# A change to a kernel

A Trainium2 kernel in raw Bass. Each change is traced through the code before it is run; then its result is given, and at the end why.

## The inputs

From the reference program:

~~~python
kernel_name = 'mk_flamingo_gated_d2_seqx_r8_8e7300'
~~~

The reference program's inputs, by name, type and shape:

~~~text
x: float32 [64, 64, 128]
ctx_1024: float32 [64, 64, 128]
g_xattn: float32 [2]
g_ffn: float32 [2]
L0_xattn_Wq: float32 [128, 128]
L0_xattn_bq: float32 [128]
L0_xattn_Wk: float32 [128, 128]
L0_xattn_bk: float32 [128]
L0_xattn_Wv: float32 [128, 128]
L0_xattn_bv: float32 [128]
L0_xattn_Wff: float32 [128, 128]
L0_xattn_bff: float32 [128]
L0_ffn_W_up: float32 [64, 1024]
L0_ffn_A_up: float32 [64, 64, 32]
L0_ffn_B_up: float32 [64, 64, 32]
L0_ffn_scale_up: float32 [1]
L0_ffn_bias_up: float32 [4096]
L0_ffn_W_down: float32 [64, 4096]
L0_ffn_A_down: float32 [64, 32, 64]
L0_ffn_B_down: float32 [64, 32, 64]
L0_ffn_scale_down: float32 [1]
L0_ffn_bias_down: float32 [1024]
L1_xattn_Wq: float32 [128, 128]
L1_xattn_bq: float32 [128]
L1_xattn_Wk: float32 [128, 128]
L1_xattn_bk: float32 [128]
L1_xattn_Wv: float32 [128, 128]
L1_xattn_bv: float32 [128]
L1_ffn_Wg: float32 [4, 128]
L1_ffn_bg: float32 [4]
L1_ffn_Wi: float32 [512, 128]
L1_ffn_Wo: float32 [128, 512]
L1_ffn_A: float32 [4, 4, 128]
L1_ffn_B: float32 [4, 512, 4]
~~~

## The kernel

This version passes the check below. Parts that the changes do not touch are left out, as marked.

~~~python
from contextlib import ExitStack
import concourse.bass as bass
from concourse import mybir
F32 = mybir.dt.float32
BF16 = mybir.dt.bfloat16
U32 = mybir.dt.uint32
I32 = mybir.dt.int32
ALU = mybir.AluOpType
ACT = mybir.ActivationFunctionType
AX_X = mybir.AxisListType.X
ROWS, D = 4096, 128
TILES = ROWS // 128
CHUNK = 4
W = CHUNK * D
CHUNKS = TILES // CHUNK
EXPERTS = 64
EPS = 1e-5
NEWTON = 3
KEEP_UP, KEEP_UP2, KEEP_DOWN, KEEP_DOWN2 = 24, 16, 36, 16
KEEP_TAIL = 12
SCALE = float(D) ** -0.5
HIDDEN, FC = 512, 4
LORA_E, LORA_R = 4, 4
LR = LORA_E * LORA_R
PROJ = LORA_E + LR
def spread(ap, axis, n):
    u = ap.unsqueeze(axis)
    shape = list(u.shape)
    shape[axis] = n
    return u.broadcast_to(shape)
def flamingo_kernel(nc, x_in, ctx_in, consts, gates, rows, cols, attn_w, w_up_router, w_down_router,
                    a_up, b_up, a_down, b_down, bias_up, bias_down, wi_t, wo_t, wg_a, lora_b, out):
    with ExitStack() as ctx:
        def sb(name, n, dt=F32, p=128):
            return ctx.enter_context(nc.sbuf_tensor(name, [p, n], dt))
        def sem(name):
            return ctx.enter_context(nc.semaphore(name))
        banks = ctx.enter_context(nc.psum_tensor("banks", [128, 8, 512], F32))
        x_res = sb("x_res", TILES * D)
# ... lines 40 to 49 left out
        w_att = sb("w_att", 7 * 128)
# ... lines 51 to 61 left out
        newton = sb("newton", 8 * CHUNK)
# ... lines 63 to 86 left out
        def step_buf(region, at, n, k):
            return region[:, at + (k % n) * W:at + (k % n) * W + W]
        def ctx_ring(L, k):
            return step_buf(region_h, 4096, 4, k) if L == 0 else step_buf(region_t, 2048, 4, k)
        A = region_a
# ... lines 92 to 132 left out
        H = region_h
# ... lines 134 to 165 left out
        consts_in, weights_in, small_in = sem("consts_in"), sem("weights_in"), sem("small_in")
        up_raw_in, down_raw_in, router_in = sem("up_raw_in"), sem("down_raw_in"), sem("router_in")
        lora_in, wd_in = sem("lora_in"), sem("wd_in")
        x_in_sem = [sem(f"x_in_{k}") for k in range(CHUNKS)]
# ... lines 170 to 172 left out
        att = [{n: sem(f"att{L}_{n}") for n in names} for L in range(2)]
# ... lines 174 to 193 left out
                  "o_pe y ratio_w ratio_pe ratio h").split()
        ff = {n: sem(f"ff_{n}") for n in fnames}
        stored = sem("stored")
        dve_step, pool_step = sem("dve_step"), sem("pool_step")
        block = ctx.enter_context(nc.Block())
        def here(k):
            return 0 <= k < CHUNKS
        ATT_STEPS = [range(CHUNKS + 5), range(CHUNKS + 3)]
        FF_STEPS = range(CHUNKS + 3)
        UP_CASTS = {2: (0,), 3: (1,), 4: (2,), 8: (3,), 9: (4,), 10: (5,), 11: (6,), 12: (7,)}
        UP_RESTS = {3: (0,), 4: (1,), 9: (2,), 11: (3,)}
        ATT1_EARLY = {3: 0, 6: 1}
        SPLIT = 8
        def split_cast(act, n, raw, hm, lo):
            tb, stage = ((0, 0), (1, 0), (0, 1), (0, 2), (1, 1), (1, 2), (0, 3), (1, 3))[n]
            src = raw[:, tb * 2048:(tb + 1) * 2048]
            if stage == 1:
                act.wait_ge(split_pool, tb + 1)
            if stage == 3:
                act.wait_ge(split_pool, tb + 3)
            dst, part = ((hm[tb], slice(0, 128)), (hm[tb], slice(64, 128)), (lo[tb], slice(0, 64)),
                         (lo[tb], slice(0, 64)))[stage]
            act.activation(dst[part, :], src[part, :], ACT.Copy).then_inc(split_act, 1)
        def split_rest(pool, n, raw, hm, lo):
            tb, part = n % 2, slice(0, 128) if n < 2 else slice(0, 64)
            src = raw[part, tb * 2048:(tb + 1) * 2048]
            pool.wait_ge(split_act, (1, 2, 4, 6)[n])
            pool.tensor_tensor(src, src, (hm if n < 2 else lo)[tb][part, :], ALU.subtract
                               ).then_inc(split_pool, 1)
        def x_blocks(t):
            return (x_bd(t).rearrange("p (n x g i) -> p n x g i", n=4, x=2, g=4),
                    xT[:, t * 128:(t + 1) * 128].rearrange("p (n i) -> p n i", n=4))
        def inverse_std(eng, link, scratch, n, ks, home, done, used):
            w = CHUNK * len(ks)
            m = mv[:, 16 * (n % 2):16 * (n % 2) + 2 * w].rearrange("p (t c) -> p t c", c=2)
            var, half = scratch[:, 0:w], scratch[:, 2 * CHUNK:2 * CHUNK + w]
            y = rstd[:, home:home + w]
            if used:
                eng.wait_ge(*used)
            link(eng.tensor_scalar(var, m[:, :, 1], EPS, None, ALU.add))
            link(eng.tensor_scalar(y.bitcast(I32), var.bitcast(I32), -0.5, float(0x5F3759DF), ALU.mult, ALU.add))
            for i in range(NEWTON):
                link(eng.tensor_tensor(half, y, y, ALU.mult))
                link(eng.tensor_tensor(half, half, var, ALU.mult))
                link(eng.tensor_scalar(half, half, -0.5, 1.5, ALU.mult, ALU.add))
                link(eng.tensor_tensor(y, half, y, ALU.mult))
            link(eng.tensor_tensor(half, m[:, :, 0], y, ALU.mult))
            link(eng.tensor_scalar(shift[:, home:home + w], half, -1.0, None, ALU.mult))
            eng.nop().then_inc(done, 1)
        M_ON_VECTOR = (6, 7)
        def q_out(L, k, eng):
            S = att[L]
            eng.wait_ge(S["q_pe"], k + 1)
            if k >= 2:
                eng.wait_ge(S["s_pe"], k - 1)
            if L == 0:
                eng.tensor_scalar(qT_s(L, k), banks[:, 3, :], bq[L], None, ALU.add).then_inc(S["q"], 1)
            else:
                eng.activation(qT_s(L, k), banks[:, 3, :], ACT.Identity, bias=bq[L]).then_inc(S["q"], 1)
        def linker(eng, step_sem):
            count = [0]
            def link(ins):
                count[0] += 1
                ins.then_inc(step_sem, 1)
                eng.wait_ge(step_sem, count[0])
            return link
        @block.sync
        def _(sp):
            sp.dma_start(x_res[:, 0:W].rearrange("p (t d) -> p t d", t=CHUNK),
                         x_in[0:CHUNK].rearrange("t p d -> p t d")).then_inc(x_in_sem[0], 16)
            sp.dma_start(const[:, :], consts).then_inc(consts_in, 16)
            sp.dma_start(ctx_ring(0, 0).rearrange("p (t d) -> p t d", t=CHUNK),
                         ctx_in[0:CHUNK].rearrange("t p d -> p t d")).then_inc(ctx_in_sem[0], 16)
            sp.dma_start(w_att[:, :], attn_w).then_inc(weights_in, 16)
            sp.dma_start(gate[:, :], gates.broadcast_to([128, 6])).then_inc(small_in, 16)
            sp.dma_start(row_c[:, :], rows.broadcast_to([128, 260])).then_inc(small_in, 16)
            sp.dma_start(col_c[:, :], cols).then_inc(small_in, 16)
            for k in range(1, CHUNKS):
                for i in range(k, k + 1) if k < 4 else range(4, CHUNKS) if k == 4 else ():
                    sp.dma_start(x_res[:, i * W:(i + 1) * W].rearrange("p (t d) -> p t d", t=CHUNK),
                                 x_in[i * CHUNK:(i + 1) * CHUNK].rearrange("t p d -> p t d")
                                 ).then_inc(x_in_sem[i], 16)
                if k >= 4:
                    sp.wait_ge(att[0]["u_pe"], k - 3)
                sp.dma_start(ctx_ring(0, k).rearrange("p (t d) -> p t d", t=CHUNK),
                             ctx_in[k * CHUNK:(k + 1) * CHUNK].rearrange("t p d -> p t d")
                             ).then_inc(ctx_in_sem[k % 4], 16)
                if k == 2:
                    for tb, table in enumerate((b_up, a_up)):
                        for half in range(2):
                            sp.dma_start(raw_up[64 * half:64 * half + 64, tb * 2048:tb * 2048 + 2048],
                                         table).then_inc(up_raw_in, 16)
                if k == 3:
                    sp.dma_start(wu, w_up_router).then_inc(router_in, 16)
                    for half in range(2):
                        sp.dma_start(bup[64 * half:64 * half + 64, :], bias_up).then_inc(router_in, 16)
                    sp.dma_start(bias_rows[:, :], bias_down).then_inc(router_in, 16)
            sp.wait_ge(g_pe, 32)
            for tb, table in enumerate((a_down, b_down)):
                for half in range(2):
                    sp.dma_start(raw_dn[64 * half:64 * half + 64, tb * 2048:tb * 2048 + 2048],
                                 table).then_inc(down_raw_in, 16)
            sp.wait_ge(s2_pe, TILES // 2)
            for half in range(2):
                sp.dma_start(wd_bd[64 * half:64 * half + 64, :].rearrange("p (j x e) -> p j x e", j=64, x=2)[:, :, half, :],
                             w_down_router).then_inc(wd_in, 16)
            sp.wait_ge(split_act, SPLIT + 6)
            for k in range(CHUNKS):
                if k >= 4:
                    sp.wait_ge(att[1]["u_pe"], k - 3)
                sp.dma_start(ctx_ring(1, k).rearrange("p (t d) -> p t d", t=CHUNK),
                             ctx_in[k * CHUNK:(k + 1) * CHUNK].rearrange("t p d -> p t d")
                             ).then_inc(ctx_in_sem[k % 4], 16)
                if k == 3:
                    sp.wait_ge(d1_pe, TILES)
                    sp.dma_start(wi_s, wi_t).then_inc(lora_in, 16)
                    sp.dma_start(wo_s, wo_t).then_inc(lora_in, 16)
                    sp.dma_start(wga_s, wg_a).then_inc(lora_in, 16)
                    for i in range(6):
                        sp.dma_start(lb_raw[i * LR:(i + 1) * LR, :], lora_b).then_inc(lora_in, 16)
            for k in range(CHUNKS):
                sp.wait_ge(ff["y"], k + 1)
                sp.dma_start(out[k * CHUNK:(k + 1) * CHUNK].rearrange("t p d -> p t d"),
                             x_res[:, k * W:(k + 1) * W].rearrange("p (t d) -> p t d", t=CHUNK)
                             ).then_inc(stored, 16)
            sp.wait_ge(stored, 16 * CHUNKS)
        @block.gpsimd
        def _(pool):
            link = linker(pool, pool_step)
            chains = [0]
            def rstd_chain(ks, home, done, used):
                chains[0] += 1
                pool.wait_ge(mv_ready, chains[0])
                inverse_std(pool, link, newton[:, 0:4 * CHUNK], chains[0] - 1, ks, home, done, used)
            def pair_chain(p, S, before):
                used = (S["ln"], 2 * p - 2) if p >= 2 else (before["ln"], 2 * p + 6) if before else None
                rstd_chain((2 * p, 2 * p + 1), 2 * CHUNK * (p % 2), S["stats"], used)
            def lora_factors(n):
                pick = lambda c: sel[:, c:c + 1].broadcast_to([96, HIDDEN])
                if n == 0:
                    pool.wait_ge(lora_in, 16 * 9)
                    link(pool.tensor_copy(lb_hi, lb_raw))
                elif n == 1:
                    link(pool.tensor_tensor(lb_raw, lb_raw, lb_hi, ALU.subtract))
                elif n == 2:
                    link(pool.tensor_copy(lb_mid, lb_raw))
                elif n == 3:
                    link(pool.tensor_tensor(lb_raw, lb_raw, lb_mid, ALU.subtract))
                    link(pool.tensor_tensor(lb_hi, lb_hi, pick(0), ALU.mult))
                elif n == 4:
                    link(pool.tensor_tensor(lb_mid, lb_mid, pick(1), ALU.mult))
                    link(pool.tensor_tensor(lb_part, lb_raw, pick(2), ALU.mult))
                elif n == 5:
                    link(pool.tensor_tensor(lb_part, lb_part, lb_mid, ALU.add))
                    pool.tensor_tensor(lb_part, lb_part, lb_hi, ALU.add).then_inc(ff["lb"], 1)
                    pool.wait_ge(ff["lb"], 1)
            def attention_step(L, j):
                S, before = att[L], att[0] if L else None
                if L == 0 and j == 0:
                    chains[0] += 1
                    pool.wait_ge(bias_ready, 2)
                if j % 2 == 0 and here(j + 2) and (L, j) != (1, 0):
                    pair_chain(j // 2 + 1, S, before)
                k = j
                if here(k):
                    pool.wait_ge(S["ln"], k + 1)
                    xk = x_res[:, k * W:(k + 1) * W].rearrange("p (t d) -> p t d", t=CHUNK)
                    pool.tensor_tensor(xk, xk, spread(bias_x[:, L * 128:(L + 1) * 128], 1, CHUNK),
                                       ALU.add).then_inc(S["xb"], 1)
                    pool.wait_ge(S["xb"], k + 1)
                k = j - 3
                if k in M_ON_VECTOR and L == 0:
                    chains[0] += 1
                elif here(k) and L == 0:
                    rstd_chain((k,), CHUNK * (4 + k % 2), m_stats, (m_ln, k - 1) if k >= 2 else None)
                elif L == 1 and j in (6, 7):
                    pair_chain(j - 6, ff, att[1])
                if L == 1 and 3 <= j < 9:
                    lora_factors(j - 3)
                for n in UP_RESTS.get(j, ()) if L == 0 else ():
                    split_rest(pool, n, raw_up, up_hm, up_lo)
                    pool.wait_ge(split_pool, n + 1)
            for tb in range(2):
                link(pool.memset(up_lo[tb][64:128, :], 0.0))
            pool.memset(region_r[:, :], 0.0).then_inc(tables_up, 1)
            pool.wait_ge(tables_up, 1)
# ... lines 380 to 407 left out
            for part in range(3):
                pool.wait_ge(xbd_ready if part == 0 else s2_pe, TILES)
                v = dn_part[part].rearrange("p (m x i) -> p m x i", m=64, x=2)
                link(pool.memset(v[0:64, :, 1, :], 0.0))
# ... lines 412 to 415 left out
            def ff_step(j):
                k = j - 2
                if here(k):
                    for fc in range(FC):
                        part = slice(fc * W, (fc + 1) * W)
                        pool.wait_ge(ff["h2"], FC * k + fc + 1)
                        pool.wait_ge(ff["h1"], FC * k + fc + 1)
                        if k >= 2 and fc == 0:
                            pool.wait_ge(ff["o_pe"], k - 1)
                        pool.tensor_tensor(h_s(k)[:, part], h1_s[:, part], h2_s[:, part], ALU.add).then_inc(ff["h"], 1)
                if j % 2 == 0 and here(j + 4):
                    pair_chain(j // 2 + 2, ff, att[1])
            for t in range(TILES):
                if t in (16, 24):
                    pair_chain((t - 16) // 8, att[1], att[0])
                pool.wait_ge(y_rows, t + 1)
                xt = x_res[:, t * 128:(t + 1) * 128]
                pool.tensor_tensor(xt, xt, y_r(t), ALU.add).then_inc(x2, 1)
                if t - 24 in ATT1_EARLY:
                    attention_step(1, ATT1_EARLY[t - 24])
            for j in ATT_STEPS[1]:
                if j >= len(ATT1_EARLY):
                    attention_step(1, j)
                if j == CHUNKS:
                    ff_step(0)
                if j == CHUNKS + 1:
                    ff_step(1)
            for j in FF_STEPS[2:]:
                ff_step(j)
        @block.scalar
        def _(act):
            def copy(dst, src):
                return act.activation(dst, src, ACT.Copy)
            act.wait_ge(small_in, 48)
            act.activation(tgate[:, :], gate[:, 0:4], ACT.Tanh).then_inc(gates_ready, 1)
            def normalise(dst, k, pairs, stats_sem, done_sem):
                act.wait_ge(stats_sem, k // 2 + 1 if pairs else k + 1)
                for i in range(CHUNK):
                    j = CHUNK * (k % 4 if pairs else 4 + k % 2) + i
                    ins = act.activation(dst[:, i * D:(i + 1) * D], x_res[:, k * W + i * D:k * W + (i + 1) * D],
                                         ACT.Identity, bias=shift[:, j:j + 1], scale=rstd[:, j:j + 1])
                ins.then_inc(done_sem, 1)
            def attention_step(L, j):
                S = att[L]
                if j == 0:
                    if L == 1:
                        act.wait_ge(db_pe, 32)
                    normalise(ln_s(L, 0), 0, True, S["stats"], S["ln"])
                k = j - 3
                if here(k):
                    act.wait_ge(S["pt_pe"], k + 1)
                    if k >= 2:
                        act.wait_ge(S["u_pe"], k - 1)
                    copy(pT_s(L, k), banks[:, 5, :]).then_inc(S["pt"], 1)
                k = j
                if here(k):
                    act.wait_ge(S["ctxT_pe"], k + 1)
                    if k >= 2:
                        act.wait_ge(S["k_pe"], k - 1)
                    copy(ctxT_s(L, k), banks[:, 0, :]).then_inc(S["ctxT"], 1)
                k = j - 2
                if here(k):
                    act.wait_ge(S["sm"], k + 1)
                    if k >= 2:
                        act.wait_ge(S["pt_pe"], k - 1)
                        act.wait_ge(S["x"], k - 1)
                    for i in range(CHUNK):
                        j2 = (k % 2) * CHUNK + i
                        ins = act.activation(prob_s(L, k)[:, i * D:(i + 1) * D], sm_s(L, k)[:, i * D:(i + 1) * D],
                                             ACT.Exp, bias=negm[:, j2:j2 + 1], scale=SCALE,
                                             accum_out=rsum[:, j2:j2 + 1])
                    ins.then_inc(S["prob"], 1)
                k = j - 1
                if here(k):
                    act.wait_ge(S["k_pe"], k + 1)
                    if k >= 2:
                        act.wait_ge(S["s_pe"], k - 1)
                    act.activation(kT_s(L, k), banks[:, 2, :], ACT.Identity, bias=bk[L]).then_inc(S["k"], 1)
                    if L == 1:
                        q_out(L, k, act)
                k = j - 5
                if L == 0 and here(k):
                    act.wait_ge(m_lnT_pe, k + 1)
                    copy(lnT_all[:, k * W:(k + 1) * W], banks[:, 0, :]).then_inc(m_lnT, 1)
                k = j + 1
                if here(k):
                    if k >= 2:
                        act.wait_ge(S["lnT_pe"], k - 1)
                    normalise(ln_s(L, k), k, True, S["stats"], S["ln"])
                k = j - 4
                if L == 0 and here(k):
                    if k >= 2:
                        act.wait_ge(m_lnT_pe, k - 1)
                        act.wait_ge(m_xt, k - 1)
                    normalise(mln_s(k), k, False, m_stats, m_ln)
                if L == 1 and j == CHUNKS - 1:
                    normalise(f_ln(0), 0, True, ff["stats"], ff["ln"])
                for n in UP_CASTS.get(j, ()) if L == 0 else ():
                    if n == 0:
                        act.wait_ge(up_raw_in, 64)
                    split_cast(act, n, raw_up, up_hm, up_lo)
            for j in ATT_STEPS[0]:
                attention_step(0, j)
            act.wait_ge(ru["log_pe"], 4)
            copy(logT_up.rearrange("p (q t n) -> p t q n", q=4, n=4),
# ... lines 521 to 526 left out
            def x_blocks_out(t):
                if t >= 3:
                    act.wait_ge(s1_pe, t - 2)
                if t == 2:
                    act.wait_ge(tables_up, 2)
                dst, src = x_blocks(t)
                for g in range(3):
                    for x in range(2):
                        q = (g // 2) * 2 + x
                        ins = copy(dst[32 * g:32 * g + 32, :, x, g, :], src[32 * q:32 * q + 32, :, :])
                ins.then_inc(xbd_ready, 1)
# ... lines 538 to 578 left out
            for k in range(4):
# ... lines 580 to 584 left out
                for v in range(0, 8, 2):
# ... lines 586 to 588 left out
                    copy(dst[:, 4 * v:4 * v + 4, :, :], src).then_inc(db_act, 1)
            def ff_front(j):
                k = j
                if here(k):
                    act.wait_ge(ff["lnT_pe"], k + 1)
                    if k >= 3:
                        act.wait_ge(ff["z2_pe"], FC * (k - 2))
                    copy(f_lnT(k), banks[:, 0, :]).then_inc(ff["lnT"], 1)
                k = j - 1
                if here(k):
                    act.wait_ge(ff["exp_in"], k + 1)
                    act.activation(r_exp, r_sh, ACT.Exp).then_inc(ff["exp"], 1)
                k = j + 1
                if here(k):
                    if k >= 2:
                        act.wait_ge(ff["lnT_pe"], k - 1)
                    normalise(f_ln(k), k, True, ff["stats"], ff["ln"])
            def ff_back(j):
                rest = l_rest.rearrange("p (m c) -> p m c", c=LR)
                parts = l_parts.rearrange("p (m six c) -> p m six c", m=2 * CHUNK, six=6)
                k = j - 1
                if here(k):
                    low = l_low.rearrange("p (m c) -> p m c", c=LR)
                    act.wait_ge(ff["low"], k + 1)
                    if k >= 1:
                        act.wait_ge(ff["lora_pe"], k)
                    copy(parts[:, :, 0, :], low).then_inc(ff["hi"], 1)
                    copy(parts[:, :, 2, :], low)
                    copy(parts[:, :, 4, :], low)
                    act.wait_ge(ff["rest"], 2 * k + 1)
                    copy(parts[:, :, 1, :], rest)
                    copy(parts[:, :, 3, :], rest).then_inc(ff["mid"], 1)
                k = j - 2
                if here(k):
                    for fc in range(FC):
                        act.wait_ge(ff["z1_pe"], FC * k + fc + 1)
                        if k >= 1 and fc == 0:
                            act.wait_ge(ff["h"], FC * k)
                        act.activation(h1_s[:, fc * W:(fc + 1) * W], banks[:, 4 + (FC * k + fc) % 3, :],
                                       ACT.Relu).then_inc(ff["h1"], 1)
                k = j - 1
                if here(k):
                    act.wait_ge(ff["rest"], 2 * k + 2)
                    copy(parts[:, :, 5, :], rest).then_inc(ff["parts"], 1)
                    act.wait_ge(ff["ratio_pe"], k + 1)
                    if k >= 1:
                        act.wait_ge(ff["h2"], FC * k)
                    copy(ratio_T, banks[:, 3, :]).then_inc(ff["ratio"], 1)
                    act.wait_ge(ff["lora_pe"], k + 1)
                    if k >= 2:
                        act.wait_ge(ff["z2_pe"], FC * (k - 1))
                    copy(lora_T(k), banks[0:96, 2, :].bitcast(BF16)).then_inc(ff["lora"], 1)
            for j in ATT_STEPS[1]:
                attention_step(1, j)
                if j == CHUNKS:
                    ff_front(0)
                    ff_back(0)
                if j == CHUNKS + 1:
                    ff_front(1)
            ff_back(1)
            for j in FF_STEPS[2:]:
                ff_front(j)
                ff_back(j)
        @block.vector
        def _(dve):
            link = linker(dve, dve_step)
            handed = [0]
            stats_of = []
            def half_statistics(k, place):
                for i in range(CHUNK):
                    at = 6 * (CHUNK * place + i)
                    ins = dve.bn_stats(stat[:, at:at + 6], x_res[:, k * W + i * D:k * W + (i + 1) * D])
                link(ins)
            def statistics(ks, done, count, half_done=False):
                n = handed[0]
                handed[0] += 1
                stats_of.append((done, count))
                if not half_done:
                    for place, k in enumerate(ks):
                        half_statistics(k, place)
                if n >= 2:
                    dve.wait_ge(*stats_of[n - 2])
                for i in range(CHUNK * len(ks)):
                    at = 16 * (n % 2) + 2 * i
                    ins = dve.bn_aggr(mv[:, at:at + 2], stat[:, 6 * i:6 * i + 6])
                ins.then_inc(mv_ready, 1)
                dve.wait_ge(mv_ready, n + 1)
            def stats(L, p):
                for k in (2 * p, 2 * p + 1):
                    if L == 0:
                        dve.wait_ge(x_in_sem[k], 16)
                    else:
                        dve.wait_ge(x2, CHUNK * (k + 1))
                statistics((2 * p, 2 * p + 1), att[L]["stats"], p + 1)
            def attention_step(L, j):
                S = att[L]
                if L == 0 and j == 0:
                    stats(0, 0)
                    inverse_std(dve, link, newton[:, 4 * CHUNK:8 * CHUNK], 0, (0, 1), 0, S["stats"], None)
                k = j - 5
                if L == 0 and here(k):
                    dve.wait_ge(m_ln, k + 1)
                    for i in range(CHUNK):
                        t = k * CHUNK + i
                        ins = dve.transpose(
                            xT[:, t * 128:(t + 1) * 128].rearrange("p (n b r) -> p b n r", n=4, b=4),
                            mln_s(k)[:, i * 128:(i + 1) * 128])
                    ins.then_inc(m_xt, 1)
# ... lines 697 to 712 left out
                if here(k):
                    dve.wait_ge(S["lnT_pe"], k + 1)
                    if k >= 2:
                        dve.wait_ge(S["q_pe"], k - 1)
                    dve.tensor_copy(lnT_s(L, k), banks[:, 1, :]).then_inc(S["lnT"], 1)
                k = j - 3
                if here(k):
                    dve.wait_ge(S["u_pe"], k + 1)
                    if k >= 2:
                        dve.wait_ge(S["o_pe"], k - 1)
                    dve.tensor_copy(uT_s(L, k), banks[:, 6, :]).then_inc(S["u"], 1)
                k = j - 1
                if here(k) and L == 0:
                    q_out(L, k, dve)
                if j % 2 == 0 and here(j + 2) and (L, j) != (1, 0):
                    stats(L, j // 2 + 1)
                if L == 0 and j == 0:
                    dve.wait_ge(gates_ready, 1)
                    dve.wait_ge(vff_pe, 1)
                    link(dve.tensor_tensor(bias_x[:, 0:128], banks[:, 7, 128:256], row_c[:, 0:128], ALU.add))
                    dve.tensor_scalar(w_vff[:, :], banks[:, 7, 0:128], tgate[:, 0:1], None, ALU.mult)
                    dve.tensor_scalar(wout[1], wout[1], tgate[:, 1:2], None, ALU.mult).then_inc(vff_ready, 1)
                    dve.tensor_scalar(bias_x[:, 0:128], bias_x[:, 0:128], tgate[:, 0:1], None,
                                      ALU.mult).then_inc(bias_ready, 1)
# ... lines 737 to 739 left out
                if here(k):
# ... lines 741 to 748 left out
                        ins = dve.scalar_tensor_tensor(xt, banks[:, 7, i * D:(i + 1) * D], rinv[:, i:i + 1],
                                                       xt, ALU.mult, ALU.add)
                    ins.then_inc(S["x"], 1)
                    if L == 0:
                        dve.wait_ge(S["x"], k + 1)
                        statistics((k,), m_stats, k + 1)
                        if k in M_ON_VECTOR:
                            inverse_std(dve, link, newton[:, 4 * CHUNK:8 * CHUNK], handed[0] - 1, (k,),
                                        CHUNK * (4 + k % 2), m_stats, (m_ln, 6))
                    elif j in (6, 7):
                        dve.wait_ge(S["x"], 2 * (j - 6) + 2)
                        statistics((2 * (j - 6), 2 * (j - 6) + 1), ff["stats"], j - 5)
            dve.wait_ge(small_in, 48)
            dve.tensor_copy(vff_tmp[:, 0:128], spread(bv0[:, 0], 1, 128)).then_inc(bv_ready, 1)
            dve.wait_ge(consts_in, 16)
            dve.tensor_copy(ident_b[:, :], ident).then_inc(ident_b_ready, 1)
            for j in ATT_STEPS[0]:
                attention_step(0, j)
            def route(S, lg, log_bank, oh, copies):
                dve.wait_ge(S["lgT_pe"], 1)
                link(dve.tensor_copy(lg, banks[:, log_bank, 0:256]))
# ... lines 770 to 890 left out
            def ff_front(j):
                k = j - 1
                if here(k):
                    dve.wait_ge(ff["proj_pe"], k + 1)
                    pk = proj(k).rearrange("p (t c) -> p t c", c=PROJ)
                    pp = banks[:, 1, 0:CHUNK * PROJ].rearrange("p (t c) -> p t c", c=PROJ)
                    dve.tensor_tensor(pk[:, :, 0:LORA_E], pp[:, :, 0:LORA_E],
                                      spread(row_c[:, 256:260], 1, CHUNK), ALU.add)
                    dve.tensor_copy(pk[:, :, LORA_E:PROJ], pp[:, :, LORA_E:PROJ]).then_inc(ff["proj"], 1)
                    dve.wait_ge(ff["proj"], k + 1)
                    lg = pk[:, :, 0:LORA_E]
                    low = pk[:, :, LORA_E:PROJ].rearrange("p t (e r) -> p t e r", e=LORA_E)
                    e3 = lambda ap: ap.rearrange("p (t e) -> p t e", e=LORA_E)
                    pair = lambda ap: ap.rearrange("p (t e f) -> p t e f", e=LORA_E, f=LORA_E)
                    link(dve.tensor_reduce(r_max, lg, AX_X, ALU.max))
                    dve.tensor_tensor(e3(r_sh), lg, spread(r_max, 2, LORA_E), ALU.subtract).then_inc(ff["exp_in"], 1)
                    other, own = spread(lg, 2, LORA_E), spread(lg, 3, LORA_E)
                    dve.tensor_tensor(pair(r_gt), other, own, ALU.is_gt)
                    link(dve.tensor_tensor(pair(r_eq), other, own, ALU.is_equal))
                    link(dve.tensor_tensor(pair(r_eq), pair(r_eq),
                                           spread(tri.rearrange("p (e f) -> p e f", f=LORA_E), 1, CHUNK), ALU.mult))
                    link(dve.tensor_tensor(r_gt, r_gt, r_eq, ALU.add))
                    link(dve.tensor_reduce(e3(r_rank), pair(r_gt), AX_X, ALU.add))
                    mask = r_mask.rearrange("p (t s e) -> p t s e", s=2, e=LORA_E)
                    link(dve.tensor_tensor(mask, spread(e3(r_rank), 2, 2),
                                           spread(spread(slot_id, 1, CHUNK), 3, LORA_E), ALU.is_equal))
                    if k >= 1:
                        dve.wait_ge(ff["parts"], k)
                    lo4 = l_low.rearrange("p (v t e r) -> p v t e r", v=2, t=CHUNK, e=LORA_E)
                    for s in range(2):
                        ins = dve.tensor_tensor(lo4[:, s], low, spread(mask[:, :, s, :], 3, LORA_R), ALU.mult)
                    link(ins)
                    dve.tensor_tensor(l_low[:, 64:128], l_low[:, 64:128], l_low[:, 0:64],
                                      ALU.subtract).then_inc(ff["low"], 1)
                    dve.wait_ge(ff["exp"], k + 1)
                    link(dve.tensor_tensor(e3(r_pick), mask[:, :, 1, :], e3(r_exp), ALU.mult))
                    if k >= 1:
                        dve.wait_ge(ff["ratio_pe"], k)
                    dve.tensor_reduce(r_ratio, e3(r_pick), AX_X, ALU.add).then_inc(ff["ratio_w"], 1)
                    link(dve.tensor_reduce(r_sum, e3(r_exp), AX_X, ALU.add))
                    link(dve.reciprocal(r_inv, r_sum))
                    link(dve.tensor_scalar(r_w0(k), r_inv, tgate[:, 3:4], None, ALU.mult))
            def ff_back(j):
                k = j - 1
                if here(k):
                    dve.wait_ge(ff["hi"], k + 1)
                    dve.tensor_tensor(m16(l_rest), m16(l_low), parts(0), ALU.subtract).then_inc(ff["rest"], 1)
                k = j - 3
                if here(k):
                    dve.wait_ge(ff["o_pe"], k + 1)
                    for i in range(CHUNK):
                        xt = x_res[:, k * W + i * D:k * W + (i + 1) * D]
                        ins = dve.scalar_tensor_tensor(xt, banks[:, 7, i * D:(i + 1) * D], r_w0(k)[:, i:i + 1], xt,
                                                       ALU.mult, ALU.add)
                    ins.then_inc(ff["y"], 1)
                k = j - 2
                if here(k):
                    dve.wait_ge(ff["ratio"], k + 1)
                    for fc in range(FC):
                        dve.wait_ge(ff["z2_pe"], FC * k + fc + 1)
                        if k >= 1 and fc == 0:
                            dve.wait_ge(ff["h"], FC * k)
                        dve.scalar_tensor_tensor(h2_s[:, fc * W:(fc + 1) * W], banks[:, 4 + (FC * k + fc) % 3, :],
                                                 0.0, ratio_T, ALU.max, ALU.mult).then_inc(ff["h2"], 1)
                        if here(k + 1) and fc == 0:
                            dve.wait_ge(ff["mid"], k + 2)
                            dve.tensor_tensor(m16(l_rest), m16(l_rest), parts(1), ALU.subtract
                                              ).then_inc(ff["rest"], 1)
                elif k == -1:
                    dve.wait_ge(ff["mid"], 1)
                    dve.tensor_tensor(m16(l_rest), m16(l_rest), parts(1), ALU.subtract).then_inc(ff["rest"], 1)
                if j % 2 == 0 and here(j + 4):
                    dve.wait_ge(att[1]["x"], j + 6)
                    statistics((j + 4, j + 5), ff["stats"], j // 2 + 3)
            for j in ATT_STEPS[1]:
                if j >= len(ATT1_EARLY):
                    attention_step(1, j)
                if j == CHUNKS:
                    ff_front(0)
                    ff_back(0)
                if j == CHUNKS + 1:
                    ff_front(1)
            ff_back(1)
            for j in FF_STEPS[2:]:
                ff_front(j)
                ff_back(j)
        @block.tensor
        def _(pe):
            def tiles4(fn):
                for i in range(CHUNK):
                    ins = fn(slice(i * D, (i + 1) * D))
                return ins
            def keep_clock(n, bank=7):
                for i in range(n):
                    pe.matmul(banks[:, bank, 0:128], ident_b[:, :], ident_b[:, :], start=True, stop=True)
            def transpose4(bank, src):
                return tiles4(lambda c: pe.transpose(banks[:, bank, c], src[:, c], ident))
            def router_up(k0, k1):
                if k0 == 0:
                    pe.wait_ge(router_in, 16 * 4)
                    pe.wait_ge(att[0]["k"], CHUNKS)
                pe.wait_ge(m_lnT, k1)
                tok = lnT_all.rearrange("p (n r) -> p n r", r=8)
                n = slice(k0 * 64, k1 * 64)
                for r in range(8):
                    ins = pe.matmul(banks[0:64, 2, n], wu[:, r * 64:(r + 1) * 64], tok[:, n, r],
                                    start=(r == 0), stop=(r == 7))
                ins.then_inc(ru["log_pe"], 1)
            def attention_step(L, j):
                S = att[L]
# ... lines 1001 to 1015 left out
                if here(k):
# ... lines 1017 to 1019 left out
                    if k >= 1:
                        pe.wait_ge(S["ctxT"], k)
                    if L == 0 and here(k - 6):
                        pe.wait_ge(m_lnT, k - 5)
                    transpose4(0, ctx_ring(L, k)).then_inc(S["ctxT_pe"], 1)
                    pe.wait_ge(S["ln"], k + 1)
                    if k >= 1:
                        pe.wait_ge(S["lnT"], k)
                    transpose4(1, ln_s(L, k)).then_inc(S["lnT_pe"], 1)
                if L == 0 and j == 0:
                    pe.wait_ge(weights_in, 16)
                    pe.wait_ge(bv_ready, 1)
                    pe.matmul(banks[:, 7, 0:128], wv0, wff_t, start=True, stop=True)
# ... lines 1033 to 1193 left out
            def gather(k, units):
                for tb, v in units:
                    ohT = (oh_a_T if tb == 0 else oh_b_T).rearrange("p (s m) -> p s m", s=2)[:, :, 64 * k:64 * k + 64]
                    if tb == 1 and v >= 4:
                        pe.wait_ge(db_act if v % 2 == 0 else db_dve, 4 * k + (v - 4) // 2 + 1)
                    elif tb == 1 or v >= 4:
                        n = 8 * k + (v - 4) % 8 + 1
                        pe.wait_ge(da_act, n)
                        pe.wait_ge(da_dve, n)
                    elif k >= 1:
                        pe.wait_ge(db_act if v % 2 == 0 else db_dve, 4 * (k - 1) + (v + 4) // 2 + 1)
                    for oi in range(4):
                        for i in range(3):
                            ins = pe.matmul(banks[:, v % 4, oi * 128:(oi + 1) * 128],
                                            part[i][:, tb, 4 * v + oi, :], ohT, start=(i == 0), stop=(i == 2))
                    ins.then_inc(da_pe if tb == 0 else db_pe, 1)
            early = [(0, v) for v in range(4)]
            later = [(0, v) for v in range(4, 8)] + [(1, v) for v in range(8)]
# ... lines 1212 to 1247 left out
                                                    b_nat[:, at:at + 32],
                                                    u_bd(t)[:, (m * 2 + s) * 64:(m * 2 + s + 1) * 64],
                                                    start=(s == 0), stop=(s == 1))
                        ins.then_inc(d2_pe, 1)
                    if k == 3 and j in ATT1_EARLY:
                        attention_step(1, ATT1_EARLY[j])
            def ff_front(j):
                if j == 0:
                    pe.wait_ge(lora_in, 16 * 9)
                k = j
                if here(k):
                    pe.wait_ge(ff["ln"], k + 1)
                    if k >= 1:
                        pe.wait_ge(ff["lnT"], k)
                    transpose4(0, f_ln(k)).then_inc(ff["lnT_pe"], 1)
                k = j - 3
                if here(k):
                    if k >= 1:
                        pe.wait_ge(ff["y"], k)
                    for i in range(CHUNK):
                        for fc in range(FC):
                            if i == 0:
                                pe.wait_ge(ff["h"], FC * k + fc + 1)
                            ins = pe.matmul(banks[:, 7, i * D:(i + 1) * D],
                                            h_s(k)[:, fc * W + i * D:fc * W + (i + 1) * D],
                                            wo_s[:, fc * 128:(fc + 1) * 128], start=(fc == 0), stop=(fc == FC - 1))
                    ins.then_inc(ff["o_pe"], 1)
                k = j - 2
                if here(k):
                    pe.wait_ge(ff["lora"], k + 1)
                    lv = lora_T(k).rearrange("p (v m) -> p v m", v=2)
                    def slot0(fc, k=k, lv=lv):
                        n = FC * k + fc
                        f = slice(fc * 128, (fc + 1) * 128)
                        if n >= 3:
                            pe.wait_ge(ff["h2"], n - 2)
                        pe.matmul(banks[:, 4 + n % 3, :], wi_s[:, f], f_lnT(k), start=True, stop=False)
                        pe.matmul(banks[:, 4 + n % 3, :], lb_part[:, f], lv[:, 0, :], start=False, stop=True,
                                  ).then_inc(ff["z1_pe"], 1)
                    def slot1(fc, k=k, lv=lv):
                        n = FC * k + fc
                        f = slice(fc * 128, (fc + 1) * 128)
                        pe.wait_ge(ff["h1"], n + 1)
                        pe.matmul(banks[:, 4 + n % 3, :], lb_part[:, f], lv[:, 1, :], start=False, stop=True,
                                  skip_group_check=True).then_inc(ff["z2_pe"], 1)
                    slot0(0)
                    slot0(1)
                    slot1(0)
                    slot0(2)
                    slot1(1)
                    slot0(3)
                    slot1(2)
                k = j
                if here(k):
                    pe.wait_ge(ff["lnT"], k + 1)
                    if k >= 1:
                        pe.wait_ge(ff["proj"], k)
                    for i in range(CHUNK):
                        ins = pe.matmul(banks[:, 1, i * PROJ:(i + 1) * PROJ], f_lnT(k)[:, i * D:(i + 1) * D],
                                        wga_s, start=True, stop=True)
                    ins.then_inc(ff["proj_pe"], 1)
                if here(j - 2):
                    slot1(3)
            def ff_back(j):
                k = j - 1
                if here(k):
                    pe.wait_ge(ff["ratio_w"], k + 1)
                    if k >= 1:
                        pe.wait_ge(ff["ratio"], k)
                    for i in range(CHUNK):
                        ins = pe.matmul(banks[:, 3, i * D:(i + 1) * D],
                                        r_ratio[:, i:i + 1].broadcast_to([128, 128]), ident, start=True, stop=True)
                    ins.then_inc(ff["ratio_pe"], 1)
                    pe.wait_ge(ff["parts"], k + 1)
                    if k >= 1:
                        pe.wait_ge(ff["lora"], k)
                    lp = l_parts.rearrange("p (m c) -> p m c", m=2 * CHUNK)
                    lb = banks[0:96, 2, :].bitcast(BF16).rearrange("p (m c) -> p m c", m=2 * CHUNK)
                    for m in range(2 * CHUNK):
                        ins = pe.transpose(lb[:, m, :], lp[:, m, :], ident_b[:, :])
                    ins.then_inc(ff["lora_pe"], 1)
            for j in ATT_STEPS[1]:
                if j >= len(ATT1_EARLY):
                    attention_step(1, j)
                if j == CHUNKS:
                    ff_front(0)
                    ff_back(0)
                if j == CHUNKS + 1:
                    ff_front(1)
            ff_back(1)
            pe.wait_ge(ff["lb"], 1)
            for n in ("s_ev", "pt", "u", "x"):
                pe.wait_ge(att[1][n], CHUNKS)
            for j in FF_STEPS[2:]:
                ff_front(j)
                ff_back(j)
def kernel(**inputs):
    import numpy as np
    import concourse.bacc as bacc
# ... lines 1347 to 1363 left out
    def t(name):
        return v[name].T
    arrays = {
# ... lines 1367 to 1382 left out
        "bias_down": np.tile(v["L0_ffn_bias_down"].reshape(8, 128), (16, 1)),
# ... lines 1384 to 1390 left out
    for name, a in arrays.items():
        a = np.ascontiguousarray(a)
        feed[f"in_{name}"] = a
        args.append(nc.dram_tensor(f"in_{name}", a.shape, _mybir.dt.from_np(a.dtype), kind="ExternalInput").ap())
    res = nc.dram_tensor("out_x", (TILES, 128, D), _mybir.dt.float32, kind="ExternalOutput").ap()
# ... lines 1396 to 1399 left out
~~~

## The check

Each version is built for the chip and then run in the instruction-level simulator with its race detector on. The run must end, and the outputs must be finite and agree with the reference within bounds. A version can fail by a data race, a semaphore race, a deadlock, NaN or inf, wrong values, a read of memory that it has not written, or a refusal by the build. The simulator fills memory that was never written with NaN and refuses most reads of bytes that still belong to an earlier tile.

## Change 1, to the kernel above

~~~diff
--- before.py
+++ after.py
@@ -200,7 +200,7 @@
             return 0 <= k < CHUNKS
         ATT_STEPS = [range(CHUNKS + 5), range(CHUNKS + 3)]
         FF_STEPS = range(CHUNKS + 3)
-        UP_CASTS = {2: (0,), 3: (1,), 4: (2,), 8: (3,), 9: (4,), 10: (5,), 11: (6,), 12: (7,)}
+        UP_CASTS = {2: (0,), 3: (1,), 6: (2,), 8: (3,), 9: (4,), 10: (5,), 11: (6,), 12: (7,)}
         UP_RESTS = {3: (0,), 4: (1,), 9: (2,), 11: (3,)}
         ATT1_EARLY = {3: 0, 6: 1}
         SPLIT = 8
@@ -259,20 +259,24 @@
             return link
         @block.sync
         def _(sp):
-            sp.dma_start(x_res[:, 0:W].rearrange("p (t d) -> p t d", t=CHUNK),
-                         x_in[0:CHUNK].rearrange("t p d -> p t d")).then_inc(x_in_sem[0], 16)
+            def rows_in(k):
+                sp.dma_start(x_res[:, k * W:(k + 1) * W].rearrange("p (t d) -> p t d", t=CHUNK),
+                             x_in[k * CHUNK:(k + 1) * CHUNK].rearrange("t p d -> p t d")).then_inc(x_in_sem[k], 16)
+            rows_in(0)
+            rows_in(1)
             sp.dma_start(const[:, :], consts).then_inc(consts_in, 16)
             sp.dma_start(ctx_ring(0, 0).rearrange("p (t d) -> p t d", t=CHUNK),
                          ctx_in[0:CHUNK].rearrange("t p d -> p t d")).then_inc(ctx_in_sem[0], 16)
-            sp.dma_start(w_att[:, :], attn_w).then_inc(weights_in, 16)
             sp.dma_start(gate[:, :], gates.broadcast_to([128, 6])).then_inc(small_in, 16)
             sp.dma_start(row_c[:, :], rows.broadcast_to([128, 260])).then_inc(small_in, 16)
             sp.dma_start(col_c[:, :], cols).then_inc(small_in, 16)
+            sp.dma_start(w_att[:, :], attn_w).then_inc(weights_in, 16)
+            rows_in(2)
+            rows_in(3)
             for k in range(1, CHUNKS):
-                for i in range(k, k + 1) if k < 4 else range(4, CHUNKS) if k == 4 else ():
-                    sp.dma_start(x_res[:, i * W:(i + 1) * W].rearrange("p (t d) -> p t d", t=CHUNK),
-                                 x_in[i * CHUNK:(i + 1) * CHUNK].rearrange("t p d -> p t d")
-                                 ).then_inc(x_in_sem[i], 16)
+                if k == 3:
+                    for i in range(4, CHUNKS):
+                        rows_in(i)
                 if k >= 4:
                     sp.wait_ge(att[0]["u_pe"], k - 3)
                 sp.dma_start(ctx_ring(0, k).rearrange("p (t d) -> p t d", t=CHUNK),
@@ -351,9 +355,10 @@
                 S, before = att[L], att[0] if L else None
                 if L == 0 and j == 0:
                     chains[0] += 1
+                if j in (2, 4) or (L, j) == (0, 0):
+                    pair_chain(j // 2 + 1, S, before)
+                if L == 0 and j == 0:
                     pool.wait_ge(bias_ready, 2)
-                if j % 2 == 0 and here(j + 2) and (L, j) != (1, 0):
-                    pair_chain(j // 2 + 1, S, before)
                 k = j
                 if here(k):
                     pool.wait_ge(S["ln"], k + 1)
@@ -366,8 +371,8 @@
                     chains[0] += 1
                 elif here(k) and L == 0:
                     rstd_chain((k,), CHUNK * (4 + k % 2), m_stats, (m_ln, k - 1) if k >= 2 else None)
-                elif L == 1 and j in (6, 7):
-                    pair_chain(j - 6, ff, att[1])
+                elif L == 1 and j in (5, 6):
+                    pair_chain(j - 5, ff, att[1])
                 if L == 1 and 3 <= j < 9:
                     lora_factors(j - 3)
                 for n in UP_RESTS.get(j, ()) if L == 0 else ():
@@ -423,8 +428,8 @@
                         if k >= 2 and fc == 0:
                             pool.wait_ge(ff["o_pe"], k - 1)
                         pool.tensor_tensor(h_s(k)[:, part], h1_s[:, part], h2_s[:, part], ALU.add).then_inc(ff["h"], 1)
-                if j % 2 == 0 and here(j + 4):
-                    pair_chain(j // 2 + 2, ff, att[1])
+                if j in (1, 2):
+                    pair_chain(j + 1, ff, att[1])
             for t in range(TILES):
                 if t in (16, 24):
                     pair_chain((t - 16) // 8, att[1], att[0])
@@ -436,7 +441,7 @@
             for j in ATT_STEPS[1]:
                 if j >= len(ATT1_EARLY):
                     attention_step(1, j)
-                if j == CHUNKS:
+                if j == CHUNKS - 1:
                     ff_step(0)
                 if j == CHUNKS + 1:
                     ff_step(1)
@@ -508,7 +513,7 @@
                         act.wait_ge(m_lnT_pe, k - 1)
                         act.wait_ge(m_xt, k - 1)
                     normalise(mln_s(k), k, False, m_stats, m_ln)
-                if L == 1 and j == CHUNKS - 1:
+                if L == 1 and j == CHUNKS - 2:
                     normalise(f_ln(0), 0, True, ff["stats"], ff["ln"])
                 for n in UP_CASTS.get(j, ()) if L == 0 else ():
                     if n == 0:
@@ -640,12 +645,13 @@
                     copy(lora_T(k), banks[0:96, 2, :].bitcast(BF16)).then_inc(ff["lora"], 1)
             for j in ATT_STEPS[1]:
                 attention_step(1, j)
-                if j == CHUNKS:
+                if j == CHUNKS - 1:
                     ff_front(0)
                     ff_back(0)
+                if j == CHUNKS:
+                    ff_front(1)
                 if j == CHUNKS + 1:
-                    ff_front(1)
-            ff_back(1)
+                    ff_back(1)
             for j in FF_STEPS[2:]:
                 ff_front(j)
                 ff_back(j)
@@ -682,9 +688,6 @@
                 statistics((2 * p, 2 * p + 1), att[L]["stats"], p + 1)
             def attention_step(L, j):
                 S = att[L]
-                if L == 0 and j == 0:
-                    stats(0, 0)
-                    inverse_std(dve, link, newton[:, 4 * CHUNK:8 * CHUNK], 0, (0, 1), 0, S["stats"], None)
                 k = j - 5
                 if L == 0 and here(k):
                     dve.wait_ge(m_ln, k + 1)
@@ -724,7 +727,7 @@
                 k = j - 1
                 if here(k) and L == 0:
                     q_out(L, k, dve)
-                if j % 2 == 0 and here(j + 2) and (L, j) != (1, 0):
+                if j in (2, 4):
                     stats(L, j // 2 + 1)
                 if L == 0 and j == 0:
                     dve.wait_ge(gates_ready, 1)
@@ -755,9 +758,12 @@
                         if k in M_ON_VECTOR:
                             inverse_std(dve, link, newton[:, 4 * CHUNK:8 * CHUNK], handed[0] - 1, (k,),
                                         CHUNK * (4 + k % 2), m_stats, (m_ln, 6))
-                    elif j in (6, 7):
-                        dve.wait_ge(S["x"], 2 * (j - 6) + 2)
-                        statistics((2 * (j - 6), 2 * (j - 6) + 1), ff["stats"], j - 5)
+                    elif j in (5, 6):
+                        dve.wait_ge(S["x"], 2 * (j - 5) + 2)
+                        statistics((2 * (j - 5), 2 * (j - 5) + 1), ff["stats"], j - 4)
+            stats(0, 0)
+            inverse_std(dve, link, newton[:, 4 * CHUNK:8 * CHUNK], 0, (0, 1), 0, att[0]["stats"], None)
+            stats(0, 1)
             dve.wait_ge(small_in, 48)
             dve.tensor_copy(vff_tmp[:, 0:128], spread(bv0[:, 0], 1, 128)).then_inc(bv_ready, 1)
             dve.wait_ge(consts_in, 16)
@@ -959,18 +965,19 @@
                 elif k == -1:
                     dve.wait_ge(ff["mid"], 1)
                     dve.tensor_tensor(m16(l_rest), m16(l_rest), parts(1), ALU.subtract).then_inc(ff["rest"], 1)
-                if j % 2 == 0 and here(j + 4):
-                    dve.wait_ge(att[1]["x"], j + 6)
-                    statistics((j + 4, j + 5), ff["stats"], j // 2 + 3)
+                if j in (1, 2):
+                    dve.wait_ge(att[1]["x"], 2 * j + 4)
+                    statistics((2 * j + 2, 2 * j + 3), ff["stats"], j + 2)
             for j in ATT_STEPS[1]:
                 if j >= len(ATT1_EARLY):
                     attention_step(1, j)
-                if j == CHUNKS:
+                if j == CHUNKS - 1:
                     ff_front(0)
                     ff_back(0)
+                if j == CHUNKS:
+                    ff_front(1)
                 if j == CHUNKS + 1:
-                    ff_front(1)
-            ff_back(1)
+                    ff_back(1)
             for j in FF_STEPS[2:]:
                 ff_front(j)
                 ff_back(j)
@@ -1254,6 +1261,8 @@
             def ff_front(j):
                 if j == 0:
                     pe.wait_ge(lora_in, 16 * 9)
+                    pe.wait_ge(att[1]["ctxT"], CHUNKS)
+                    pe.wait_ge(att[1]["lnT"], CHUNKS)
                 k = j
                 if here(k):
                     pe.wait_ge(ff["ln"], k + 1)
@@ -1329,12 +1338,13 @@
             for j in ATT_STEPS[1]:
                 if j >= len(ATT1_EARLY):
                     attention_step(1, j)
-                if j == CHUNKS:
+                if j == CHUNKS - 1:
                     ff_front(0)
                     ff_back(0)
+                if j == CHUNKS:
+                    ff_front(1)
                 if j == CHUNKS + 1:
-                    ff_front(1)
-            ff_back(1)
+                    ff_back(1)
             pe.wait_ge(ff["lb"], 1)
             for n in ("s_ev", "pt", "u", "x"):
                 pe.wait_ge(att[1][n], CHUNKS)
~~~

### Trace

1. Hunks in order.
- UP_CASTS: cast 2 moves from j=4 to j=6 (`split_act`, `split_pool`).
- SP: `rows_in(k)`; row chunks 0 to 3 issue early, 4 to 7 at k==3; `w_att` follows the small tables.
- Pool: pair 1 of layer 0 goes before `bias_ready`; ff pairs 0, 1 move to j=5, 6; ff pairs 2, 3 to `ff_step` 1, 2; `ff_step(0)` to j=7.
- ACT: `f_ln(0)` moves to j=6; `ff_front(0)`, `ff_back(0)` to j=7, `ff_front(1)` to 8, `ff_back(1)` to 9.
- DVE: `stats(0,0)`, its chain and `stats(0,1)` go before the small-table wait; ff statistics and ff calls move as on ACT.
- PE: two waits in `ff_front(0)`; calls move likewise (banks 0, 1, 2, 3).

2. Does the cast move break the split order? Cast 2 is stage 1 of table 0 and waits `split_pool` 1, given by rest 0 on Pool at j=3. Rest 1 at j=4 waits `split_act` 2, given by casts at j=2, 3. Rest 2 at j=9 waits `split_act` 4, given by casts at j=6 and j=8. The order 0 to 7 is kept, and SP's `SPLIT + 6` count is unchanged.

3. Are all eight row chunks loaded once? Calls 0, 1, 2, 3 precede the loop, and k=3 adds 4 to 7. Each has its own `x_in_sem[k]`, raised by 16. `ctx_in_sem` and `small_in` counts are unchanged, and `small_in` is still awaited at its total of 48. Chunks 4 to 7 issue before the first `u_pe` wait at k=4, so DVE's early wait for chunks 2 and 3 depends on no compute. The Trainium skill's DMA page gives no completion order between DMAs; every consumer uses the full count.

4. Early DVE statistics. `stats(0,0)` gives `mv_ready` 1, the DVE chain raises attention stats to 1, and `stats(0,1)` gives `mv_ready` 2. Pool's chain counter is bumped to 1, so `pair_chain(1)` waits for 2. Could Pool's increment meet the wait for stats 1? It follows `mv_ready` 2, which DVE produces only after its linked chain and the `nop` increment in its stream. So the order is fixed. `mv` halves are 0..15 and 16..31; homes are 0..7 and 8..15; DVE's scratch is `newton` 16..31 and Pool's is 0..15. `stat` is reused only after `dve.wait_ge(mv_ready, n + 1)`. Nothing in these calls needs `small_in` or constants.

5. Handout order in layer 0. DVE: pair 0, pair 1, pair 2 at j=2, m 0 at j=3, pair 3 then m 1 at j=4. Pool takes pair 1 at j=0, pair 2 at j=2, m 0 at j=3, pair 3 then m 1 at j=4. They match, and conditions j in (2, 4) equal the old ones apart from the moved j=0 case.

6. Does DVE wait for its own later `x`? The new lines wait x 2 at j=5 and x 4 at j=6. The offset of that section's k is left out. ATT_STEPS[1] ends at j=10 and all eight chunks must be added, so k is at least j-3. With `uT` at j-3 feeding `o_pe`, k=j-3 fits. Then x is 3 at j=5 and 4 at j=6: both waits are met by earlier increments. `ff_back(1)` waits for 6 at j=9, where x is 7; `ff_back(2)` waits for 8 after the loop.

7. Layer 1 chain order. DVE: pair 2 at j=2, pair 3 at j=4, ff 0 at j=5, ff 1 at j=6, ff 2 in `ff_back(1)`, ff 3 in `ff_back(2)`. Pool: j=2, 4, 5, 6, `ff_step(1)`, `ff_step(2)`, the same order. The reuse waits of `rstd`: ff 0 waits attention `ln` 6, given by ACT at j=4; ff 1 waits 8, given at j=6; ff 2 waits ff `ln` 2; ff 3 waits 4. Is there a cycle at j=6? ACT normalises k=7 there before asking for ff stats 1, which needs only Pool's j=5. Pool's ff 1 then gets `ln` 8. It closes.

8. Bank 0 and bank 1 at j=7. PE writes f_ln transposes to bank 0 after `pe.wait_ge(att[1]["ctxT"], CHUNKS)` and projections to bank 1 after `lnT` reaches 8. ACT's `ctxT` of k=7 is at its j=7. DVE's `lnT` copy has its k left out; PE issues transposes for both in one block, and completion of chunk 7 at DVE j=7 is the consistent reading. These waits stop a PE write against a DVE or ACT read, the collision of which the Trainium skill's PSUM page warns.

9. ff step 1 as a cycle. At j=8 PE transposes chunk 1 after ff `ln` 2, made in ACT's `ff_front(0)`, and ff `lnT` 1, also made there. It then waits ff `proj` 1 from DVE's `ff_front(1)`. That DVE block waits `exp` 1 from ACT's `ff_front(1)`, which first needs `lnT_pe` 2, already issued by PE. ACT's normalise of chunk 2 needs ff stats 2 from Pool at j=6. The wait graph runs forward.

10. Banks 2 and 3 at j=9. ACT evacuates the last `k` and `q` at j=8, before issuing `exp` in `ff_front(1)`. PE's ratio matmul waits `ratio_w` 1, which DVE raises after waiting `exp` 1. The skill's PSUM page says the ScalarE queue is strict FIFO, so bank 3's last read precedes the write through exp; bank 2's transposes come later still behind `parts` 1. ACT raises `parts` before waiting for `ratio_pe` and `lora_pe`; DVE supplies both `rest` increments in `ff_back(1)`. No cycle.

11. Later ff steps. `ff_step(2)` on Pool adds h for chunk 0 before pair 3; those adds need h1 and h2, which do not need stats 4. `f_ln(4)` in `ff_front(3)` needs stats 3, from `ff_step(1)`; `f_ln(6)` in `ff_front(5)` needs stats 4. PE still waits `s_ev`, `pt`, `u`, `x` at 8 before taking banks 4 to 7.

12. SBUF aliasing. `f_ln(0)` is now written at j=6, where the printed waits on `ctxT_pe` and `lnT_pe` prove the `ln_s` transposes through k=5, against k=6 at j=7 before. Would it overlay the slot of `ln_s(1, 6)`? The definitions of `f_ln`, `f_lnT`, `ratio_T`, `lora_T` and the attention rings are left out, so this stays open; likewise `ratio_T` at j=9 beside a live `pT_s`. `f_ln(1)` is safe against the attention transposes of `ln_s`, since it follows ff `lnT_pe` 1.

13. Weighing. No fault follows from printed lines. The riskiest seen access is the PE write of banks 0 and 1 at j=7, closed by the two new waits on `ctxT` and `lnT`. The remaining risk is a race from hidden overlays, chiefly `f_ln(0)`. The forecast is a pass.

Verdict before the run: it passes the check (chance of passing: 66 in 100).

### Result

The version passed the check.

## Why change 1 passed

A near version failed with a data race:

~~~text
PsumBankConflict: PSUM bank conflict (core 0): PE WRITE(banks) and the earlier Activation READ(banks) both use PSUM bank 0, partitions 0-31, and nothing orders them: the earlier instruction is Activation instruction #518 and engine PE is only synchronized with Activation instructions through #517.
Prior Instruction I-2043 : ACT Activation wait:S[att1_k_pe]>=6 out=[dt.float32@region_x_set+512:[[4096, 128], [1, 512]]] in=[dt.float32@banks_set:[[4096, 128], [1, 512]], 0, 1, 0] func=ActivationFunctionType.Copy  update:S[att1_ctxT]++1
[cut]
~~~

From that version to this one:

~~~diff
--- before.py
+++ after.py
@@ -1262,4 +1262,6 @@
                 if j == 0:
                     pe.wait_ge(lora_in, 16 * 9)
+                    pe.wait_ge(att[1]["ctxT"], CHUNKS)
+                    pe.wait_ge(att[1]["lnT"], CHUNKS)
                 k = j
                 if here(k):
~~~

The change starts the feed-forward front one step earlier: `ff_front(0)` now runs at `j == CHUNKS - 1`, the step that also handles attention chunk 7. On PE, `attention_step(1, 7)` transposes chunk 7 into banks 0 and 1, and `ff_front(0)` then does `transpose4(0, f_ln(k))` and, into bank 1, the projection matmuls. With k = 0 its `if k >= 1` wait is skipped, and `ff["ln"]` 1 is raised at ACT's j=6, before ACT's chunk-7 copy of bank 0.

The near version lacks only the two added waits. Its message names the pair: a PE write of bank 0 against an ACT Copy read that raises `att1_ctxT` and waits `att1_k_pe` 6, which is `copy(ctxT_s(L, k), banks[:, 0, :])` at k = 7. PE was synchronised one ACT instruction short. `pe.wait_ge(att[1]["ctxT"], CHUNKS)` orders the write after that eighth copy. `lnT` does the same for bank 1 and DVE; no run shows that half alone.

The rule is in the message, and the Trainium skill's PSUM page agrees: two engines on one bank and quadrant must be ordered. Before the change, ACT and PE reached `ff_front(0)` at j=8, and `ff["ln"]` 1 still came from j=7, whose normalise follows the chunk-7 copy in ACT's stream.

The trace in hindsight. Step 8 decided it: it names the two new waits and the PE write against an ACT or DVE read that they order.

Step 10 stands: ACT evacuates the last `k` and `q` in `attention_step(1, 8)`, which precedes `ff_front(1)` and its `exp` in ACT's stream.

Step 6 inferred the k of the `x` section, and step 8 DVE's `lnT` index, because the lines that set them are left out. Step 12 left the overlays of `f_ln(0)` and `ratio_T` open because their definitions are not printed; the pass settles them for the simulator's race detector, and not for the chip.

To carry over. When a stage that reuses PSUM banks is moved earlier beside the last trip of the stage before it, check that its first write, whose own `k >= 1` wait is skipped, waits for the last reader of each bank.
